# A change to a kernel

A Trainium2 kernel in Tile for eight cores. Each change is traced through the code before it is run; then its result is given, and at the end why.

## The reference

~~~python
import numpy as np
import jax
import jax.numpy as jnp
def _softmax(x, axis=-1):
    return jax.nn.softmax(x, axis=axis)
def _gelu(x):
    return jax.nn.gelu(x, approximate=True)
def _silu(x):
    return jax.nn.silu(x)
def _sigmoid(x):
    return jax.nn.sigmoid(x)
def _layernorm(x, axis=-1, eps=1e-05):
    m = jnp.mean(x, axis=axis, keepdims=True)
    v = jnp.var(x, axis=axis, keepdims=True)
    return (x - m) / jnp.sqrt(v + eps)
def _scatter_add(tgt, idx, src, axis=0):
    return tgt.at[idx].add(src)
def _segment_sum(src, seg, n):
    return jax.ops.segment_sum(src, seg, n)
kernel_name = 'mk_adj_resnorm_d2_adj_r2_6a0649'
def setup_float32(seed: int=0):
    np.random.seed(seed)
    _w = jnp.asarray
    def _rec_inputs():
        import jax
        import jax.numpy as jnp
        _gk = jax.random.key(0)
        x = -0.0002928 + 1 * jax.random.normal(jax.random.fold_in(_gk, 1), (2048, 256), jnp.float32)
        _a = jax.random.bernoulli(jax.random.fold_in(_gk, 2), 0.000976562, (2048, 2048))
        _a = jnp.logical_or(_a, jnp.swapaxes(_a, -1, -2))
        _a = jnp.logical_or(_a, jnp.eye(2048, dtype=bool))
        _af = _a.astype(jnp.float32)
        _af = _af * jax.random.uniform(jax.random.fold_in(_gk, 3), (2048, 2048), jnp.float32, 0.05, 5.41998)
        adj = _af
        return (x, adj)
    x, adj = _rec_inputs()
    def _L0_gnn_setup():
        import jax, jax.numpy as jnp
        import numpy as np
        N = 4096
        D = 256
        EPS = 1e-12
        key = jax.random.key(0)
        k1, k2 = jax.random.split(key)
        cur = jax.random.normal(k1, (N, D), dtype=jnp.float32)
        incidence_m = jax.random.normal(k2, (N, N), dtype=jnp.float32)
        return {'cur': cur, 'incidence_m': incidence_m}
    _L0_gnn_all = _L0_gnn_setup()
    _L0_gnn_in = {k: v for k, v in _L0_gnn_all.items() if k in ()}
    del _L0_gnn_all
    def _L1_gnn_setup():
        import jax, jax.numpy as jnp
        import numpy as np
        N = 3072
        D_IN = 256
        D_OUT = 256
        DENSITY = 0.005
        key = jax.random.key(0)
        ks = jax.random.split(key, 12)
        x = jax.random.normal(ks[0], (N, D_IN), dtype=jnp.float32)
        adj_a = (jax.random.uniform(ks[1], (N, N)) < DENSITY).astype(jnp.float32)
        adj_b = (jax.random.uniform(ks[2], (N, N)) < DENSITY).astype(jnp.float32)
        W_sa = jax.random.normal(ks[3], (D_IN, D_OUT), dtype=jnp.float32) * (1.414 / np.sqrt(D_IN + D_OUT))
        a_sa = jax.random.normal(ks[4], (1, 2 * D_OUT), dtype=jnp.float32) * (1.414 / np.sqrt(1 + 2 * D_OUT))
        stdv = 1.0 / np.sqrt(D_OUT)
        W_gcnb = jax.random.uniform(ks[5], (D_IN, D_OUT), minval=-stdv, maxval=stdv, dtype=jnp.float32)
        b_gcnb = jax.random.uniform(ks[6], (D_OUT,), minval=-stdv, maxval=stdv, dtype=jnp.float32)
        s = 1.0 / np.sqrt(2 * D_IN)
        Wa = jax.random.uniform(ks[7], (1, 2 * D_IN), minval=-s, maxval=s, dtype=jnp.float32)
        ba = jax.random.uniform(ks[8], (1,), minval=-s, maxval=s, dtype=jnp.float32)
        Wb = jax.random.uniform(ks[9], (1, 2 * D_IN), minval=-s, maxval=s, dtype=jnp.float32)
        bb = jax.random.uniform(ks[10], (1,), minval=-s, maxval=s, dtype=jnp.float32)
        return {'x': x, 'adj_a': adj_a, 'adj_b': adj_b, 'W_sa': W_sa, 'a_sa': a_sa, 'W_gcnb': W_gcnb, 'b_gcnb': b_gcnb, 'Wa': Wa, 'ba': ba, 'Wb': Wb, 'bb': bb}
    _L1_gnn_all = _L1_gnn_setup()
    _L1_gnn_in = {k: v for k, v in _L1_gnn_all.items() if k in ('W_sa', 'a_sa', 'W_gcnb', 'b_gcnb', 'Wa', 'ba', 'Wb', 'bb')}
    del _L1_gnn_all
    return {'x': x, 'adj': adj, 'L1_gnn_W_sa': _L1_gnn_in['W_sa'], 'L1_gnn_a_sa': _L1_gnn_in['a_sa'], 'L1_gnn_W_gcnb': _L1_gnn_in['W_gcnb'], 'L1_gnn_b_gcnb': _L1_gnn_in['b_gcnb'], 'L1_gnn_Wa': _L1_gnn_in['Wa'], 'L1_gnn_ba': _L1_gnn_in['ba'], 'L1_gnn_Wb': _L1_gnn_in['Wb'], 'L1_gnn_bb': _L1_gnn_in['bb']}
def reference_float32(x, adj, L1_gnn_W_sa, L1_gnn_a_sa, L1_gnn_W_gcnb, L1_gnn_b_gcnb, L1_gnn_Wa, L1_gnn_ba, L1_gnn_Wb, L1_gnn_bb):
    import jax
    import jax.numpy as jnp
    def _L0_gnn_ref(cur, incidence_m):
        import jax, jax.numpy as jnp
        import numpy as np
        N = 4096
        D = 256
        EPS = 1e-12
        mask = incidence_m > 0
        head = jax.lax.stop_gradient(mask.astype(incidence_m.dtype))
        head = head / jnp.maximum(jnp.sqrt(jnp.sum(head * head, axis=-1, keepdims=True)), EPS)
        inc = incidence_m + head
        edge_fea = inc @ cur
        edge_degree = jnp.sum(inc, axis=-1, keepdims=True)
        return edge_fea / edge_degree
    def _L1_gnn_ref(x, adj_a, adj_b, W_sa, a_sa, W_gcnb, b_gcnb, Wa, ba, Wb, bb):
        import jax, jax.numpy as jnp
        import numpy as np
        N = 3072
        D_IN = 256
        D_OUT = 256
        DENSITY = 0.005
        type_sum_a = adj_a @ x
        type_sum_b = adj_b @ x
        attn_a = jax.nn.sigmoid(jnp.concatenate([type_sum_a, x], axis=1) @ Wa.T + ba)
        attn_b = jax.nn.sigmoid(jnp.concatenate([type_sum_b, x], axis=1) @ Wb.T + bb)
        h = x @ W_sa
        Hd = h.shape[1]
        s_left = h @ a_sa[0, :Hd]
        s_right = h @ a_sa[0, Hd:]
        scores = s_left[:, None] + s_right[None, :]
        e = jnp.where(adj_a != 0, jnp.exp(-jax.nn.leaky_relu(scores, 0.01)), 0.0)
        attn = e / (jnp.sum(e, axis=1, keepdims=True) + 1e-05)
        x_a = attn @ h
        x_b = adj_b @ (x @ W_gcnb) + b_gcnb
        return jax.nn.sigmoid(attn_a * x_a + attn_b * x_b)
    x = _layernorm(x + _L0_gnn_ref(x, adj), axis=-1)
    x = _layernorm(x + _L1_gnn_ref(x, adj, adj, L1_gnn_W_sa, L1_gnn_a_sa, L1_gnn_W_gcnb, L1_gnn_b_gcnb, L1_gnn_Wa, L1_gnn_ba, L1_gnn_Wb, L1_gnn_bb), axis=-1)
    return x
_drawn_inputs = setup_float32
def setup_float32(seed=0):
    import zlib
    import numpy as np
    out = dict(_drawn_inputs(seed))
    spreads = {}
    factors = {'L1_gnn_a_sa': 2.986, 'L1_gnn_b_gcnb': 8.0}
    for name, (base, spread) in spreads.items():
        noise = np.random.default_rng([zlib.crc32(name.encode()), seed]).standard_normal(out[name].shape)
        drawn = base * np.exp(spread * noise) if base else spread * noise
        out[name] = jnp.asarray(drawn.astype(out[name].dtype))
    for name, factor in factors.items():
        out[name] = (out[name] * factor).astype(out[name].dtype)
    return out
def setup_inputs():
    return {k: jnp.asarray(v).astype(jnp.bfloat16) for k, v in setup_float32(0).items()}
def reference(**inputs):
    out = reference_float32(**{k: v.astype(jnp.float32) for k, v in inputs.items()})
    return jax.tree.map(lambda v: v.astype(jnp.bfloat16), out)
~~~

## The kernel

This version passes the check below.

~~~python
from concourse import bass, mybir
from concourse.libnrt import PhysicalAddress, get_dma_mask_from_physical, logical_to_physical_core_id
F32 = mybir.dt.float32
BF16 = mybir.dt.bfloat16
ALU = mybir.AluOpType
ACT = mybir.ActivationFunctionType
ENG = mybir.EngineType
PSUM = bass.MemoryType.PSUM
GROUPS = [list(range(8))]
BIG = 1e30
D = 256
PIECES = ((0, 0, 64), (0, 64, 128), (1, 0, 64), (1, 64, 128))
def input_shard_spec():
    return {"adj": (("core_a", "core_b", "hbm"), None)}
def kernel(tc, ins, outs):
    nc = tc.nc
    x, adj = ins["x"], ins["adj"]
    W_sa, a_sa = ins["L1_gnn_W_sa"], ins["L1_gnn_a_sa"]
    W_g, b_g = ins["L1_gnn_W_gcnb"], ins["L1_gnn_b_gcnb"]
    Wa, ba, Wb, bb = ins["L1_gnn_Wa"], ins["L1_gnn_ba"], ins["L1_gnn_Wb"], ins["L1_gnn_bb"]
    out = outs[0]
    V, S, G, T = nc.vector, nc.scalar, nc.gpsimd, nc.tensor
    AX = mybir.AxisListType.X
    with tc.tile_pool(name="c", bufs=1) as cp, tc.tile_pool(name="w", bufs=2) as wp, tc.tile_pool(
        name="ps", bufs=1, space=PSUM
    ) as pp, tc.manual_schedule(engines={ENG.PE, ENG.DVE, ENG.Activation, ENG.SP, ENG.Pool}):
        a0c = [cp.tile([128, 512], BF16, name=f"a0c{c}") for c in range(4)]
        a1h = [cp.tile([128, 1024], BF16, name=f"a1h{c}") for c in range(2)]
        a_nat = [[a[:] for a in a0c], [a1h[c // 2][:, (c % 2) * 512 : (c % 2 + 1) * 512] for c in range(4)]]
        m_nat = [[cp.tile([128, 512], BF16, name=f"m_nat{t}{c}") for c in range(4)] for t in range(2)]
        x_sb = [cp.tile([128, 4, 257], BF16, name=f"x_sb{c}") for c in range(4)]
        x_loc = cp.tile([128, 2, D], BF16, name="x_loc")
        wsa = cp.tile([128, 2, D], BF16, name="wsa")
        wsaT = cp.tile([128, 2, D], BF16, name="wsaT")
        wg = cp.tile([128, 2, 258], BF16, name="wg")
        wr2 = cp.tile([128, 2, 2], BF16, name="wr2")
        bg_row = cp.tile([1, 258], BF16, name="bg_row")
        a_row = cp.tile([1, 512], BF16, name="a_row")
        a_rep = cp.tile([128, 4, 128], BF16, name="a_rep")
        ones_m = cp.tile([128, 128], BF16, name="ones_m")
        ident = cp.tile([128, 128], BF16, name="ident")
        eps = cp.tile([128, 2], F32, name="eps")
        NH = cp.tile([128, 1], F32, name="NH")
        warm = cp.tile([128, 512], BF16, name="warm")
        dummy = cp.tile([128, 1], F32, name="dummy")
        at = cp.tile([128, 16, 256], BF16, name="at")
        nt = cp.tile([128, 16, 256], BF16, name="nt")
        edge = cp.tile([128, 16, 256], BF16, name="edge")
        eraw = cp.tile([128, 4, 2, 256], BF16, name="eraw")
        sl_sb = cp.tile([128, 256], F32, name="sl_sb")
        et = cp.tile([128, 16, 256], BF16, name="et")
        x1p = [cp.tile([128, 258], BF16, name=f"x1p{t}") for t in range(2)]
        x1a = [cp.tile([128, 8, 130], BF16, name=f"x1a{t}") for t in range(2)]
        x1b = [cp.tile([128, 8, 128], BF16, name=f"x1b{t}") for t in range(2)]
        x1t = cp.tile([128, 2, 256], BF16, name="x1t")
        sr = [cp.tile([128, 8, 1], F32, name=f"sr{t}") for t in range(2)]
        nsr = [cp.tile([128, 8, 1], F32, name=f"nsr{t}") for t in range(2)]
        msr = [cp.tile([128, 8, 1], F32, name=f"msr{t}") for t in range(2)]
        csr = [cp.tile([128, 8, 1], F32, name=f"csr{t}") for t in range(2)]
        th = cp.tile([128, 2, 2], F32, name="th")
        sg = cp.tile([128, 2, 2], F32, name="sg")
        isg = cp.tile([128, 2], F32, name="isg")
        den = cp.tile([128, 2], F32, name="den")
        ca = cp.tile([128, 2], F32, name="ca")
        wl_rep = cp.tile([128, 2, 128], BF16, name="wl_rep")
        pe = cp.tile([128, 2], F32, name="pe")
        uA = cp.tile([128, 2, 256], BF16, name="uA")
        hp = [cp.tile([128, 258], BF16, name=f"hp{t}") for t in range(2)]
        hg = [cp.tile([128, 8, 258], BF16, name=f"hg{t}") for t in range(2)]
        o_loc = [cp.tile([128, D], BF16, name=f"o_loc{t}") for t in range(2)]
        og = [cp.tile([128, 8, D], BF16, name=f"og{t}") for t in range(2)]
        V.memset(warm[:], 0.0)
        for c in range(4):
            V.memset(x_sb[c][:, :, 256:257], 1.0)
        V.memset(eps[:], 1e-5)
        V.memset(NH[:], -0.5)
        for t in range(2):
            V.memset(hp[t][:, 256:258], 1.0)
        V.memset(og[1][:], 0.0)
        xv = x.rearrange("(c q p) d -> c p q d", p=128, q=4)
        def load_a0(eng, c):
            eng.dma_start(a_nat[0][c], adj[0:128, c * 512 : (c + 1) * 512])
        def load_a1(eng, c):
            eng.dma_start(a1h[c][:], adj[128:256, c * 1024 : (c + 1) * 1024])
        def load_x(eng, c):
            eng.dma_start(x_sb[c][:, :, 0:256], xv[c])
        load_a0(nc.sync, 0)
        load_a0(S, 2)
        load_a0(nc.sync, 1)
        load_a0(S, 3)
        S.activation(dummy[:], eps[:, 0:1], ACT.Sqrt)
        load_a1(nc.sync, 0)
        load_a1(nc.sync, 1)
        load_x(nc.sync, 0)
        load_x(nc.sync, 1)
        nc.sync.dma_start(wsa[:], W_sa.rearrange("(k p) d -> p k d", p=128))
        load_x(nc.sync, 2)
        load_x(nc.sync, 3)
        pid = nc.sync.partition_id()
        nc.sync.dma_start(x_loc[:], x[bass.ds(pid * 256, 256), :].rearrange("(t p) d -> p t d", t=2))
        G.dma_start(a_row[:], a_sa[:, :])
        G.memset(ident[:], 1.0)
        G.affine_select(
            out=ident[:], in_=ident[:], pattern=[[1, 128]], compare_op=ALU.is_equal, fill=0.0, base=0,
            channel_multiplier=-1,
        )
        G.memset(ones_m[:], 1.0)
        G.memset(og[0][:], 0.0)
        coll = tc.collective(
            replica_groups=GROUPS,
            shared_outs=[x1a[0][:], x1b[0][:], x1a[1][:], x1b[1][:], hg[0][:], hg[1][:], og[0][:], og[1][:]], sems=10,
        )
        cc = coll.__enter__()
        nc.sync.dma_start(wg[:, :, 0:256], W_g.rearrange("(k p) d -> p k d", p=128))
        with nc.allow_non_contiguous_dma(reason="tiny"):
            for n, W in ((0, Wa), (1, Wb)):
                wv = W.rearrange("o (h k p) -> (o p) h k", p=128, k=2)
                nc.sync.dma_start(wg[:, :, 256 + n], wv[:, 0, :])
                nc.sync.dma_start(wr2[:, :, n], wv[:, 1, :])
            nc.sync.dma_start(bg_row[:, 0:256], b_g.rearrange("(o n) -> o n", o=1))
            nc.sync.dma_start(bg_row[:, 256:257], ba.rearrange("(o n) -> o n", o=1))
            nc.sync.dma_start(bg_row[:, 257:258], bb.rearrange("(o n) -> o n", o=1))
        def bank(name, n, dt=F32):
            return pp.tile([128, 512], dt, name=name, tag=f"b{n}")
        def warmup(n, w):
            for _ in range(n):
                T.matmul(w, warm[:, 0:128], warm[:, 0 : w.shape[-1]], start=True, stop=True, skip_group_check=True)
        trs, trs_at = {}, {}
        def a_tr(t, g, n, eng=S):
            tr = bank(f"tr{t}{g}", n)
            trs[t, g] = tr
            for q in range(4):
                T.matmul(
                    tr[:, q * 128 : (q + 1) * 128], a_nat[t][g][:, q * 128 : (q + 1) * 128], ident[:],
                    start=(q == 0), stop=(q == 3), skip_group_check=True,
                )
            js, sl = slice(4 * g, 4 * g + 4), slice(t * 128, (t + 1) * 128)
            trs_at[t, g] = lambda e: (e.copy if e is S else e.tensor_copy)(
                at[:, js, sl], tr[:].rearrange("p (q i) -> p q i", q=4)
            )
            if eng is not None:
                trs_at[t, g](eng)
        def m_tr(t, g, eng):
            tr = trs[t, g]
            for q in range(4):
                T.matmul(
                    tr[:, q * 128 : (q + 1) * 128], m_nat[t][g][:, q * 128 : (q + 1) * 128], dg[t][:],
                    start=False, stop=(q == 3), skip_group_check=True,
                )
            js, sl = slice(4 * g, 4 * g + 4), slice(t * 128, (t + 1) * 128)
            src = tr[:].rearrange("p (q i) -> p q i", q=4)
            if eng is S:
                S.copy(nt[:, js, sl], src)
            else:
                V.tensor_copy(nt[:, js, sl], src)
        def mm1(t, g):
            for q in range(4):
                j = 4 * g + q
                T.matmul(
                    acc[t][:, 0:257], nt[:, j, t * 128 : (t + 1) * 128], x_sb[g][:, q, :],
                    start=(j == 0), stop=(j == 15),
                )
        cn = [cp.tile([128, 4], F32, name=f"cn{t}") for t in range(2)]
        dg = [cp.tile([128, 128], BF16, name=f"dg{t}") for t in range(2)]
        rr = [cp.tile([128, 1], F32, name=f"rr{t}") for t in range(2)]
        def count(t, c):
            V.tensor_scalar(
                out=m_nat[t][c][:], in0=a_nat[t][c], scalar1=0.0, scalar2=0.0, op0=ALU.is_gt, op1=ALU.add,
                accum_out=cn[t][:, c : c + 1],
            )
        def ratio(t):
            cj = wp.tile([128, 4], F32, name="cj")
            cm = wp.tile([128, 1], F32, name="cm")
            V.tensor_scalar(
                out=cj[:], in0=cn[t][:], scalar1=2.5e-25, scalar2=0.0, op0=ALU.max, op1=ALU.add, accum_out=cm[:]
            )
            G.tensor_tensor(out=rr[t][:], in0=cm[:], in1=NH[:], op=ALU.pow)
        def diag(t):
            V.tensor_scalar(out=dg[t][:], in0=ident[:], scalar1=rr[t][:], scalar2=None, op0=ALU.mult)
        def big(t, g, eng=V):
            js, sl = slice(4 * g, 4 * g + 4), slice(t * 128, (t + 1) * 128)
            if g >= 2:
                eng.tensor_scalar(
                    out=edge[:, js, sl], in0=at[:, js, sl], scalar1=0.0, scalar2=None, op0=ALU.not_equal
                )
            else:
                eng.tensor_scalar(
                    out=edge[:, js, sl], in0=at[:, js, sl], scalar1=0.0, scalar2=BIG, op0=ALU.is_equal, op1=ALU.mult
                )
        def ln1(t, fill=()):
            fill = list(fill)
            w = wp.tile([128, D], F32, name="w")
            deg = acc[t][:, 256:257]
            V.scalar_tensor_tensor(
                out=w[:], in0=x_loc[:, t, :], scalar=deg, in1=acc[t][:, 0:256], op0=ALU.mult, op1=ALU.add
            )
            e2 = wp.tile([128, 1], F32, name="e2")
            V.tensor_scalar(out=e2[:], in0=deg, scalar1=deg, scalar2=1e-5, op0=ALU.mult, op1=ALU.mult)
            st = wp.tile([128, 6], F32, name="st")
            mv = wp.tile([128, 2], F32, name="mv")
            V.bn_stats(out=st[:], in_=w[:])
            if fill:
                fill.pop(0)()
            V.bn_aggr(out=mv[:], in_=st[:])
            sd = wp.tile([128, 1], F32, name="sd")
            S.activation(sd[:], mv[:, 1:2], ACT.Sqrt, bias=e2[:])
            dot = wp.tile([128, 1], F32, name="dot")
            junk = wp.tile([128, D], F32, name="junk")
            V.scalar_tensor_tensor(
                out=junk[:], in0=w[:], scalar=mv[:, 0:1], in1=mi[:, 0:256], op0=ALU.subtract, op1=ALU.mult,
                accum_out=dot[:],
            )
            rs = wp.tile([128, 1], F32, name="rs")
            V.reciprocal(rs[:], sd[:])
            V.tensor_scalar(out=x1p[t][:, 0:1], in0=dot[:], scalar1=rs[:], scalar2=None, op0=ALU.mult)
            V.tensor_scalar(
                out=x1p[t][:, 2:258], in0=w[:], scalar1=mv[:, 0:1], scalar2=rs[:], op0=ALU.subtract, op1=ALU.mult
            )
            V.scalar_tensor_tensor(
                out=x1p[t][:, 1:2], in0=dot[:], scalar=rs[:], in1=x1p[t][:, 0:1], op0=ALU.mult, op1=ALU.subtract
            )
        incs = {}
        def send(s, dst, src):
            incs[s] = incs.get(s, 0) + cc.remote_dma_broadcast_einops(
                dst, src, remote_sem=cc.sems[s], repeat="R p f -> S p R f"
            )
        def left_a(t):
            sl = slice(t * 128, (t + 1) * 128)
            tx = bank("tx", 5 if t == 0 else 4, BF16)
            for k in range(2):
                T.transpose(tx[:, k * 128 : (k + 1) * 128], x1p[t][:, 2 + k * 128 : 130 + k * 128], ident[:])
            (S.copy if t == 0 else V.tensor_copy)(x1t[:, :, sl], tx[:, 0:256].rearrange("p (k i) -> p k i", k=2))
        def left_b(t):
            for k in range(2):
                T.matmul(
                    sl_ps[:, t * 128 : (t + 1) * 128], wl_rep[:, k, :], x1t[:, k, t * 128 : (t + 1) * 128],
                    start=(k == 0), stop=(k == 1), skip_group_check=True,
                )
        def left_c(t):
            S.copy(sl_sb[:, t * 128 : (t + 1) * 128], sl_ps[:, t * 128 : (t + 1) * 128])
        wps = bank("wps", 0)
        warmup(4, wps[:])
        warmup(1, wps[:, 0:128])
        arp = bank("arp", 0)
        for g in (0, 2, 1, 3):
            a_tr(0, g, 1 + g)
            count(0, g)
        ratio(0)
        for b in range(4):
            T.matmul(
                arp[:, b * 128 : (b + 1) * 128], a_row[0:1, b * 128 : (b + 1) * 128], ones_m[0:1, :],
                start=(b == 0), stop=(b == 3), skip_group_check=True,
            )
        S.copy(a_rep[:], arp[:].rearrange("p (q i) -> p q i", q=4))
        count(1, 0)
        diag(0)
        big(0, 0, G)
        a_tr(1, 0, 6, eng=None)
        a_tr(1, 1, 5, eng=None)
        count(1, 1)
        count(1, 2)
        a_tr(1, 2, 7, eng=None)
        m_tr(0, 0, S)
        m_tr(0, 1, V)
        m_tr(0, 2, S)
        m_tr(0, 3, S)
        count(1, 3)
        ratio(1)
        big(0, 1, G)
        acc = [bank("acc0", 0), None]
        mm1(0, 0)
        a_tr(1, 3, 1, eng=None)
        wtp = bank("wtp", 2, BF16)
        for b in range(2):
            for k in range(2):
                T.transpose(
                    wtp[:, (2 * b + k) * 128 : (2 * b + k + 1) * 128], wsa[:, k, b * 128 : (b + 1) * 128], ident[:]
                )
        trs_at[1, 0](V)
        diag(1)
        trs_at[1, 1](V)
        S.copy(wsaT[:], wtp[:].rearrange("p (b d) -> p b d", b=2))
        trs_at[1, 2](S)
        trs_at[1, 3](S)
        big(1, 0, G)
        mm1(0, 1)
        mm1(0, 2)
        big(0, 2)
        m_tr(1, 0, V)
        mm1(0, 3)
        mi = bank("mi", 3)
        for b in range(2):
            T.matmul(mi[:, 0:256], a_rep[:, 2 + b, :], wsaT[:, b, :], start=(b == 0), stop=(b == 1))
        m_tr(1, 1, S)
        m_tr(1, 2, S)
        ln1(0)
        m_tr(1, 3, S)
        big(0, 3)
        big(1, 1)
        big(1, 2)
        big(1, 3)
        acc[1] = bank("acc1", 6)
        mm1(1, 0)
        mm1(1, 1)
        mm1(1, 2)
        mm1(1, 3)
        send(0, x1a[0][:], x1p[0][:, 0:130])
        send(1, x1b[0][:], x1p[0][:, 130:258])
        def project(t):
            ph = bank("ph", 2)
            for k in range(2):
                T.matmul(
                    ph[:, 0:256], x1t[:, k, t * 128 : (t + 1) * 128], wsa[:, k, :], start=(k == 0), stop=(k == 1)
                )
            S.copy(hp[t][:, 0:256], ph[:, 0:256])
            send(3 * t + 2, hg[t][:], hp[t][:])
        left_a(0)
        wlp = bank("wlp", 4)
        for k in range(2):
            for b in range(2):
                T.matmul(
                    wlp[:, k * 128 : (k + 1) * 128], wsaT[:, b, k * 128 : (k + 1) * 128], a_rep[:, b, :],
                    start=(b == 0), stop=(b == 1),
                )
        S.copy(wl_rep[:], wlp[:, 0:256].rearrange("p (k d) -> p k d", k=2))
        project(0)
        sl_ps = bank("sl_ps", 5)
        left_b(0)
        fbs = [bank("fb0", 1), bank("fb1", 7)]
        for t in range(2):
            T.matmul(fbs[t][:, 0:258], ones_m[0:1, :], bg_row[:], start=True, stop=False, skip_group_check=True)
        UA = bank("UA", 0)
        def xs(t, r, k):
            return x1a[t][:, r, 2:130] if k == 0 else x1b[t][:, r, :]
        def mma(t, k):
            for r in range(8):
                T.matmul(
                    UA[:, k * 256 : (k + 1) * 256], xs(t, r, k), at[:, 2 * r + t, :],
                    start=(t == 0 and r == 0 and k == 0), stop=(t == 1 and r == 7), skip_group_check=True,
                )
        opened = set()
        def mme(t, h, rs, stop=False):
            for r in rs:
                T.matmul(
                    UE[h][:, 0:257], et[:, 2 * r + t, h * 128 : (h + 1) * 128], hg[t][:, r, 0:257],
                    start=h not in opened, stop=stop and r == rs[-1], skip_group_check=True,
                )
                opened.add(h)
        def escale(t):
            G.tensor_tensor(out=sr[t][:], in0=x1a[t][:, :, 0:1], in1=x1a[t][:, :, 1:2], op=ALU.add)
            G.tensor_scalar(out=msr[t][:], in0=sr[t][:], scalar1=-1.0, scalar2=None, op0=ALU.mult)
            G.tensor_scalar(out=csr[t][:], in0=sr[t][:], scalar1=1.0 / 0.99, scalar2=None, op0=ALU.mult)
            G.tensor_scalar(out=nsr[t][:], in0=sr[t][:], scalar1=-0.01, scalar2=None, op0=ALU.mult)
        def escore(t, r):
            j = 2 * r + t
            sc = wp.tile([128, 256], F32, name="sc", bufs=4)
            V.scalar_tensor_tensor(
                out=sc[:], in0=sl_sb[:], scalar=sr[t][:, r, :], in1=edge[:, j, :], op0=ALU.add, op1=ALU.max
            )
            S.activation(et[:, j, :], sc[:], ACT.Exp, bias=nsr[t][:, r, :], scale=-0.99)
        def escore2(t, r):
            sc = wp.tile([128, 2, 256], F32, name="sc2", bufs=3)
            for q in range(2):
                V.tensor_scalar(
                    out=sc[:, q, :], in0=sl_sb[:], scalar1=msr[t][:, r + q, :], scalar2=csr[t][:, r + q, :],
                    op0=ALU.max, op1=ALU.add,
                )
            er = eraw[:, 2 * t + r // 2 - 2, :, :]
            S.activation(er, sc[:], ACT.Exp, scale=-0.99)
            js = slice(2 * r + t, 2 * r + t + 3, 2)
            G.tensor_tensor(out=et[:, js, :], in0=er, in1=edge[:, js, :], op=ALU.mult)
        for i, ap in ((0, x1a[0]), (1, x1b[0]), (2, hg[0])):
            cc.wait_inc(cc.sems[i], incs[i], acquire=[ap[:]])
        mma(0, 0)
        escale(0)
        ln1(1)
        left_c(0)
        S.activation(dummy[:], eps[:, 0:1], ACT.Exp)
        send(3, x1a[1][:], x1p[1][:, 0:130])
        send(4, x1b[1][:], x1p[1][:, 130:258])
        left_a(1)
        for r in range(2):
            T.matmul(
                UA[:, 256:512], xs(0, r, 1), at[:, 2 * r, :], start=False, stop=False, skip_group_check=True,
            )
        left_b(1)
        left_c(1)
        project(1)
        for i, ap in ((3, x1a[1]), (4, x1b[1]), (5, hg[1])):
            cc.wait_inc(cc.sems[i], incs[i], acquire=[ap[:]])
        escale(1)
        for r in range(2, 8):
            T.matmul(
                UA[:, 256:512], xs(0, r, 1), at[:, 2 * r, :], start=False, stop=False, skip_group_check=True,
            )
        escore2(0, 4)
        slc = bank("slc", 3)
        for t in range(2):
            for k in range(2):
                T.matmul(
                    slc[:, t : t + 1], x1t[:, k, t * 128 : (t + 1) * 128], wl_rep[:, k, 0:1],
                    start=(t == 0 and k == 0), stop=(k == 1), skip_group_check=True,
                )
        S.activation(pe[:], slc[:, 0:2], ACT.Exp, scale=0.01)
        for t in range(2):
            for k in range(2):
                T.matmul(
                    fbs[t][:, 256:258], x1t[:, k, t * 128 : (t + 1) * 128], wr2[:, k, :], start=False, stop=False,
                    skip_group_check=True,
                )
        mma(1, 0)
        mma(1, 1)
        UE = [bank("UE0", 6), bank("UE1", 4)]
        escore2(0, 6)
        for r in range(4):
            escore(0, r)
            if r == 1:
                S.copy(uA[:], UA[:].rearrange("p (k i) -> p k i", k=2))
        escore2(1, 4)
        escore2(1, 6)
        mme(0, 0, (4, 5, 0, 1))
        mme(0, 1, (4, 5, 0, 1))
        for t in range(2):
            sl = slice(t * 128, (t + 1) * 128)
            for k in range(2):
                T.matmul(
                    fbs[t][:, 0:258], uA[:, k, sl], wg[:, k, :], start=False, stop=(k == 1), skip_group_check=True
                )
            S.activation(th[:, t, :], fbs[t][:, 256:258], ACT.Tanh, scale=0.5)
        mme(0, 0, (2, 3, 6, 7))
        mme(0, 1, (2, 3, 6, 7))
        escore(1, 0)
        escore(1, 1)
        escore(1, 2)
        escore(1, 3)
        V.tensor_scalar(out=pe[:], in0=pe[:], scalar1=1e-5, scalar2=None, op0=ALU.mult)
        V.tensor_scalar(out=sg[:], in0=th[:], scalar1=0.5, scalar2=0.5, op0=ALU.mult, op1=ALU.add)
        t1s = []
        for t in range(2):
            t1 = wp.tile([128, D], F32, name="t1")
            V.tensor_scalar(out=t1[:], in0=fbs[t][:, 0:256], scalar1=sg[:, t, 1:2], scalar2=None, op0=ALU.mult)
            t1s.append(t1)
        V.reciprocal(isg[:], sg[:, :, 0])
        mme(1, 0, (4, 5))
        mme(1, 1, (4, 5))
        mme(1, 0, (0, 1))
        mme(1, 1, (0, 1))
        mme(1, 0, (2, 6, 7, 3), stop=True)
        mme(1, 1, (2, 6, 7, 3), stop=True)
        y2s, mvs, rss = [None, None], [None, None], [None, None]
        def weight(t):
            V.scalar_tensor_tensor(
                out=den[:, t : t + 1], in0=UE[t][:, 256:257], scalar=pe[:, t : t + 1], in1=isg[:, t : t + 1],
                op0=ALU.add, op1=ALU.mult,
            )
            V.reciprocal(ca[:, t : t + 1], den[:, t : t + 1])
        def mix(t):
            t2 = wp.tile([128, D], F32, name="t2")
            V.scalar_tensor_tensor(
                out=t2[:], in0=UE[t][:, 0:256], scalar=ca[:, t : t + 1], in1=t1s[t][:], op0=ALU.mult, op1=ALU.add
            )
            t3 = wp.tile([128, D], F32, name="t3")
            S.activation(t3[:], t2[:], ACT.Tanh, scale=0.5)
            y2s[t] = t3
        def residual(t):
            y2 = wp.tile([128, D], F32, name="y2")
            V.scalar_tensor_tensor(
                out=y2[:], in0=y2s[t][:], scalar=0.5, in1=x1p[t][:, 2:258], op0=ALU.mult, op1=ALU.add
            )
            y2s[t] = y2
        def moments(t):
            st = wp.tile([128, 6], F32, name="st2")
            mvs[t] = wp.tile([128, 2], F32, name="mv2")
            V.bn_stats(out=st[:], in_=y2s[t][:])
            V.bn_aggr(out=mvs[t][:], in_=st[:])
            rss[t] = wp.tile([128, 1], F32, name="rs2")
            if t == 0:
                v = wp.tile([128, 1], F32, name="v2")
                V.tensor_scalar(out=v[:], in0=mvs[t][:, 1:2], scalar1=1e-5, scalar2=None, op0=ALU.add)
                G.tensor_tensor(out=rss[t][:], in0=v[:], in1=NH[:], op=ALU.pow)
            else:
                sd = wp.tile([128, 1], F32, name="sd2")
                S.activation(sd[:], mvs[t][:, 1:2], ACT.Sqrt, bias=eps[:, 0:1])
                def late():
                    V.reciprocal(rss[t][:], sd[:])
                return late
        def finish(t):
            V.tensor_scalar(
                out=o_loc[t][:], in0=y2s[t][:], scalar1=mvs[t][:, 0:1], scalar2=rss[t][:], op0=ALU.subtract,
                op1=ALU.mult,
            )
        weight(0)
        mix(0)
        weight(1)
        residual(0)
        mix(1)
        S.activation(dummy[:], eps[:, 0:1], ACT.Sqrt)
        moments(0)
        residual(1)
        late = moments(1)
        finish(0)
        late()
        finish(1)
        for arm in tc.SwitchCoreId([ENG.Pool]):
            me = arm.logical % 8
            dst = logical_to_physical_core_id(arm.logical - me, arm.node_id_4, trn_type="TRN2")
            pa = PhysicalAddress.from_phys(dst, node_id=arm.node_id_4)
            mask = get_dma_mask_from_physical(arm.pa.phys % 128, dst)
            for i, (t, lo, hi) in enumerate(PIECES):
                cc.remote_dma(
                    og[t][lo:hi, me, :], o_loc[t][lo:hi, :], remote_sem=cc.sems[6 + i], pid=pa.pnc,
                    routing_id=pa.rid, dma_engine_mask=mask,
                )
            if me == 0:
                total = 0
                for r in range(8):
                    src = logical_to_physical_core_id(arm.logical - me + r, arm.node_id_4, trn_type="TRN2")
                    total += bin(get_dma_mask_from_physical(src, dst)).count("1")
                for i, (t, lo, hi) in enumerate(PIECES):
                    cc.wait_inc(cc.sems[6 + i], total, acquire=[og[t][lo:hi]])
        coll.__exit__(None, None, None)
        ov = out.rearrange("(r t p) d -> t p r d", p=128, t=2)
        for t, lo, hi in PIECES:
            nc.sync.dma_start(ov[t][lo:hi], og[t][lo:hi])
~~~

## The check

Each version is built for the chip and then run in the instruction-level simulator with its race detector on. The run must end, and the outputs must be finite and agree with the reference within bounds. A version can fail by a data race, a semaphore race, a deadlock, NaN or inf, wrong values, a read of memory that it has not written, or a refusal by the build. The simulator fills memory that was never written with NaN and refuses most reads of bytes that still belong to an earlier tile. Tile gives a tile its slot at its first write; tiles of one tag take their slots in the order in which the code first writes them, while other ready work may be reordered; a deadlock over slots is found when the kernel is built.

## Change 1, to the kernel above

~~~diff
--- before.py
+++ after.py
@@ -54,9 +54,8 @@
         x1b = [cp.tile([128, 8, 128], BF16, name=f"x1b{t}") for t in range(2)]
         x1t = cp.tile([128, 2, 256], BF16, name="x1t")
         sr = [cp.tile([128, 8, 1], F32, name=f"sr{t}") for t in range(2)]
-        nsr = [cp.tile([128, 8, 1], F32, name=f"nsr{t}") for t in range(2)]
-        msr = [cp.tile([128, 8, 1], F32, name=f"msr{t}") for t in range(2)]
-        csr = [cp.tile([128, 8, 1], F32, name=f"csr{t}") for t in range(2)]
+        msr = [cp.tile([128, 3, 8], F32, name=f"msr{t}") for t in range(2)]
+        kmul = cp.tile([128, 3, 8], F32, name="kmul")
         th = cp.tile([128, 2, 2], F32, name="th")
         sg = cp.tile([128, 2, 2], F32, name="sg")
         isg = cp.tile([128, 2], F32, name="isg")
@@ -74,6 +73,8 @@
             V.memset(x_sb[c][:, :, 256:257], 1.0)
         V.memset(eps[:], 1e-5)
         V.memset(NH[:], -0.5)
+        for i, v in enumerate((-1.0, 1.0 / 0.99, -0.01)):
+            V.memset(kmul[:, i, :], v)
         for t in range(2):
             V.memset(hp[t][:, 256:258], 1.0)
         V.memset(og[1][:], 0.0)
@@ -212,10 +213,15 @@
             )
             rs = wp.tile([128, 1], F32, name="rs")
             V.reciprocal(rs[:], sd[:])
-            V.tensor_scalar(out=x1p[t][:, 0:1], in0=dot[:], scalar1=rs[:], scalar2=None, op0=ALU.mult)
+            def high():
+                V.tensor_scalar(out=x1p[t][:, 0:1], in0=dot[:], scalar1=rs[:], scalar2=None, op0=ALU.mult)
+            if t == 0:
+                high()
             V.tensor_scalar(
                 out=x1p[t][:, 2:258], in0=w[:], scalar1=mv[:, 0:1], scalar2=rs[:], op0=ALU.subtract, op1=ALU.mult
             )
+            if t == 1:
+                high()
             V.scalar_tensor_tensor(
                 out=x1p[t][:, 1:2], in0=dot[:], scalar=rs[:], in1=x1p[t][:, 0:1], op0=ALU.mult, op1=ALU.subtract
             )
@@ -296,9 +302,6 @@
         ln1(0)
         m_tr(1, 3, S)
         big(0, 3)
-        big(1, 1)
-        big(1, 2)
-        big(1, 3)
         acc[1] = bank("acc1", 6)
         mm1(1, 0)
         mm1(1, 1)
@@ -348,21 +351,22 @@
                 opened.add(h)
         def escale(t):
             G.tensor_tensor(out=sr[t][:], in0=x1a[t][:, :, 0:1], in1=x1a[t][:, :, 1:2], op=ALU.add)
-            G.tensor_scalar(out=msr[t][:], in0=sr[t][:], scalar1=-1.0, scalar2=None, op0=ALU.mult)
-            G.tensor_scalar(out=csr[t][:], in0=sr[t][:], scalar1=1.0 / 0.99, scalar2=None, op0=ALU.mult)
-            G.tensor_scalar(out=nsr[t][:], in0=sr[t][:], scalar1=-0.01, scalar2=None, op0=ALU.mult)
+            G.tensor_tensor(
+                out=msr[t][:], in0=kmul[:], in1=sr[t][:].rearrange("p r o -> p o r").to_broadcast([128, 3, 8]),
+                op=ALU.mult,
+            )
         def escore(t, r):
             j = 2 * r + t
             sc = wp.tile([128, 256], F32, name="sc", bufs=4)
             V.scalar_tensor_tensor(
                 out=sc[:], in0=sl_sb[:], scalar=sr[t][:, r, :], in1=edge[:, j, :], op0=ALU.add, op1=ALU.max
             )
-            S.activation(et[:, j, :], sc[:], ACT.Exp, bias=nsr[t][:, r, :], scale=-0.99)
+            S.activation(et[:, j, :], sc[:], ACT.Exp, bias=msr[t][:, 2, r : r + 1], scale=-0.99)
         def escore2(t, r):
             sc = wp.tile([128, 2, 256], F32, name="sc2", bufs=3)
             for q in range(2):
                 V.tensor_scalar(
-                    out=sc[:, q, :], in0=sl_sb[:], scalar1=msr[t][:, r + q, :], scalar2=csr[t][:, r + q, :],
+                    out=sc[:, q, :], in0=sl_sb[:], scalar1=msr[t][:, 0, r + q : r + q + 1], scalar2=msr[t][:, 1, r + q : r + q + 1],
                     op0=ALU.max, op1=ALU.add,
                 )
             er = eraw[:, 2 * t + r // 2 - 2, :, :]
@@ -378,22 +382,24 @@
         S.activation(dummy[:], eps[:, 0:1], ACT.Exp)
         send(3, x1a[1][:], x1p[1][:, 0:130])
         send(4, x1b[1][:], x1p[1][:, 130:258])
+        def mma_k1(rs):
+            for r in rs:
+                T.matmul(
+                    UA[:, 256:512], xs(0, r, 1), at[:, 2 * r, :], start=False, stop=False, skip_group_check=True,
+                )
         left_a(1)
-        for r in range(2):
-            T.matmul(
-                UA[:, 256:512], xs(0, r, 1), at[:, 2 * r, :], start=False, stop=False, skip_group_check=True,
-            )
+        mma_k1(range(0, 3))
+        big(1, 1)
+        big(1, 2)
+        big(1, 3)
         left_b(1)
         left_c(1)
         project(1)
         for i, ap in ((3, x1a[1]), (4, x1b[1]), (5, hg[1])):
             cc.wait_inc(cc.sems[i], incs[i], acquire=[ap[:]])
         escale(1)
-        for r in range(2, 8):
-            T.matmul(
-                UA[:, 256:512], xs(0, r, 1), at[:, 2 * r, :], start=False, stop=False, skip_group_check=True,
-            )
-        escore2(0, 4)
+        mma_k1(range(3, 8))
+        escore(0, 0)
         slc = bank("slc", 3)
         for t in range(2):
             for k in range(2):
@@ -401,7 +407,6 @@
                     slc[:, t : t + 1], x1t[:, k, t * 128 : (t + 1) * 128], wl_rep[:, k, 0:1],
                     start=(t == 0 and k == 0), stop=(k == 1), skip_group_check=True,
                 )
-        S.activation(pe[:], slc[:, 0:2], ACT.Exp, scale=0.01)
         for t in range(2):
             for k in range(2):
                 T.matmul(
@@ -411,25 +416,29 @@
         mma(1, 0)
         mma(1, 1)
         UE = [bank("UE0", 6), bank("UE1", 4)]
+        escore2(0, 4)
         escore2(0, 6)
-        for r in range(4):
-            escore(0, r)
-            if r == 1:
-                S.copy(uA[:], UA[:].rearrange("p (k i) -> p k i", k=2))
+        escore(0, 1)
+        S.activation(pe[:], slc[:, 0:2], ACT.Exp, scale=0.01)
         escore2(1, 4)
         escore2(1, 6)
-        mme(0, 0, (4, 5, 0, 1))
-        mme(0, 1, (4, 5, 0, 1))
+        escore(0, 2)
+        S.copy(uA[:], UA[:].rearrange("p (k i) -> p k i", k=2))
+        escore(0, 3)
+        mme(0, 0, (0, 4, 5, 1))
+        mme(0, 1, (0, 4, 5, 1))
+        mme(0, 0, (6, 7))
         for t in range(2):
             sl = slice(t * 128, (t + 1) * 128)
             for k in range(2):
                 T.matmul(
                     fbs[t][:, 0:258], uA[:, k, sl], wg[:, k, :], start=False, stop=(k == 1), skip_group_check=True
                 )
+        mme(0, 0, (2, 3))
+        mme(0, 1, (6, 7, 2, 3))
+        escore(1, 0)
+        for t in range(2):
             S.activation(th[:, t, :], fbs[t][:, 256:258], ACT.Tanh, scale=0.5)
-        mme(0, 0, (2, 3, 6, 7))
-        mme(0, 1, (2, 3, 6, 7))
-        escore(1, 0)
         escore(1, 1)
         escore(1, 2)
         escore(1, 3)
@@ -440,27 +449,28 @@
             t1 = wp.tile([128, D], F32, name="t1")
             V.tensor_scalar(out=t1[:], in0=fbs[t][:, 0:256], scalar1=sg[:, t, 1:2], scalar2=None, op0=ALU.mult)
             t1s.append(t1)
-        V.reciprocal(isg[:], sg[:, :, 0])
+        V.tensor_scalar(out=isg[:], in0=sg[:, :, 0], scalar1=1e-30, scalar2=None, op0=ALU.max)
+        V.reciprocal(isg[:], isg[:])
         mme(1, 0, (4, 5))
         mme(1, 1, (4, 5))
-        mme(1, 0, (0, 1))
-        mme(1, 1, (0, 1))
-        mme(1, 0, (2, 6, 7, 3), stop=True)
-        mme(1, 1, (2, 6, 7, 3), stop=True)
+        mme(1, 0, (6, 7, 0, 1, 2, 3), stop=True)
+        mme(1, 1, (6, 7, 0, 1, 2, 3), stop=True)
         y2s, mvs, rss = [None, None], [None, None], [None, None]
         def weight(t):
             V.scalar_tensor_tensor(
                 out=den[:, t : t + 1], in0=UE[t][:, 256:257], scalar=pe[:, t : t + 1], in1=isg[:, t : t + 1],
                 op0=ALU.add, op1=ALU.mult,
             )
-            V.reciprocal(ca[:, t : t + 1], den[:, t : t + 1])
         def mix(t):
             t2 = wp.tile([128, D], F32, name="t2")
             V.scalar_tensor_tensor(
-                out=t2[:], in0=UE[t][:, 0:256], scalar=ca[:, t : t + 1], in1=t1s[t][:], op0=ALU.mult, op1=ALU.add
-            )
+                out=t2[:], in0=t1s[t][:], scalar=den[:, t : t + 1], in1=UE[t][:, 0:256], op0=ALU.mult, op1=ALU.add
+            )
+            y2s[t] = t2
+        def gate(t):
+            V.reciprocal(ca[:, t : t + 1], den[:, t : t + 1])
             t3 = wp.tile([128, D], F32, name="t3")
-            S.activation(t3[:], t2[:], ACT.Tanh, scale=0.5)
+            S.activation(t3[:], y2s[t][:], ACT.Tanh, scale=ca[:, t : t + 1])
             y2s[t] = t3
         def residual(t):
             y2 = wp.tile([128, D], F32, name="y2")
@@ -472,6 +482,8 @@
             st = wp.tile([128, 6], F32, name="st2")
             mvs[t] = wp.tile([128, 2], F32, name="mv2")
             V.bn_stats(out=st[:], in_=y2s[t][:])
+            if t == 1:
+                finish(0)
             V.bn_aggr(out=mvs[t][:], in_=st[:])
             rss[t] = wp.tile([128, 1], F32, name="rs2")
             if t == 0:
@@ -492,14 +504,14 @@
         weight(0)
         mix(0)
         weight(1)
+        gate(0)
+        mix(1)
+        gate(1)
+        S.activation(dummy[:], eps[:, 0:1], ACT.Sqrt)
         residual(0)
-        mix(1)
-        S.activation(dummy[:], eps[:, 0:1], ACT.Sqrt)
         moments(0)
         residual(1)
-        late = moments(1)
-        finish(0)
-        late()
+        moments(1)()
         finish(1)
         for arm in tc.SwitchCoreId([ENG.Pool]):
             me = arm.logical % 8
~~~

### Trace

1. Hunks in order.
 - `nsr`, `msr`, `csr` (each `[128,8,1]`) become one `msr[t]` `[128,3,8]`, plus a constant tile `kmul` `[128,3,8]`.
 - Three V memsets fill the rows of `kmul`.
 - `ln1` moves the write of `x1p[1][:,0:1]` behind the wide write, for t=1 only.
 - `big(1,1..3)` move from before `mm1(1,·)` to after `left_a(1)`; buffers `at`, `edge`.
 - `escale` drops three G scalings for one broadcast multiply; `escore` and `escore2` take new indices.
 - The `UA[:,256:512]` matmuls for t=0 are split 3+5 instead of 2+6.
 - The escore order changes, `pe`'s Exp and the `uA` copy move, and the mme order changes (banks b6, b4, b3, b0).
 - `th` moves behind `escore(1,0)`.
 - `isg` gets a max with 1e-30.
 - `weight`, `mix` and the new `gate` rewrite the gating algebra.
 - `finish(0)` moves into `moments(1)`, and the tail order changes.

2. Are all three rows of `kmul` written before use? The loop `for i, v in enumerate((-1.0, 1.0 / 0.99, -0.01))` writes i=0, 1, 2 over 8 columns each, which is the whole tile. The G read in `escale(0)` comes much later, and Tile tracks the dependency. Its other operand is `sr` `[128,8,1]`, rearranged to `[128,1,8]` and broadcast to `[128,3,8]`. All operands lie in SBUF, so GpSimd may read them.

3. Do the new indices name the right factors? Row 0 is -sr, row 1 is sr/0.99 and row 2 is -0.01·sr.
 - `escore` uses row 2 as bias: exp(-0.99·max(s, edge) - 0.01·sr), as before.
 - `escore2` at r=4, q=0 uses `msr[t][:, 0, 4:5]` as the max operand and `msr[t][:, 1, 4:5]` as the addend: -0.99·(max(sl,-sr) + sr/0.99), the old expression.
 - At r=6, q=1 the slice is 7:8, the last column.
 Values are unchanged.

4. `ln1(1)`: the third instruction reads `x1p[t][:, 0:1]`, and `high()` stands before it in both branches. `rs` and `dot` are written earlier. The sends of `x1p[1][:,0:130]` come after `ln1(1)` in the code. This hunk alters no value.

5. Is `edge` complete for t=1 before any score reads it? `escore(0,0)` reads `edge[:,0,:]` over all 256 columns. Columns 128:256 of j=0..3 come from `big(1,0,G)`, which did not move. `big(1,1)` covers j=4..7, first read by `escore(0,2)` with j=4. `big(1,2)` and `big(1,3)` cover j=8..15, first read by `escore2(0,4)`. All are issued before `escale(1)`, ahead of every score. Their source `at` is filled by `trs_at[1,·]` long before.

6. UA: `mma(0,0)` starts bank b0 at r=0, k=0, which clears the written-bits for the whole bank. The k=1 half then has clear bits, so r=0 overwrites and r=1..7 add. Ranges 0..2 and 3..7 cover all eight. The matmuls of `mma(1,·)` add to both halves, and the `uA` copy follows them.

7. Could the moved readers lock slots?
 - `slc` takes tag b3 after `mi`, whose last reader is `ln1(1)`, already issued on V.
 - `UE0` takes b6 after `acc[1]`, also released by `ln1(1)`. `UE1` takes b4 after tx of t=1, read by V.
 - `sc` (4 slots) and `sc2` (3 slots) are written on V in the same order in which S reads them: (0,0), pair (0,4), pair (0,6), (0,1), pair (1,4), pair (1,6), (0,2), (0,3), (1,0) and so on. The S instructions between them (`pe`, the `uA` copy, the two `th`) wait only on earlier PE work. The `uA` copy waits for `mma(1,1)`, which needs no score. The `th` activations wait for the fbs matmuls. On PE these stand behind mme of r=0, 4, 5, 1, 6, 7, all produced by earlier S and G work.
 No cycle appears.

8. Does mme still cover each r once? For t=0, h=0: (0,4,5,1), (6,7), (2,3), eight values. For h=1: (0,4,5,1), (6,7,2,3), eight. For t=1: (4,5) plus (6,7,0,1,2,3), eight, with stop at the end. `opened` gives a single start per bank. The sums are complete.

9. Tail order: `finish(0)` inside `moments(1)` is called after `moments(0)` has set `mvs[0]` and `rss[0]`, and the function is defined before the call. `moments(1)()` runs `late`, then `finish(1)` reads `rss[1]`. The tags t2, t3 and y2 each have two slots for two tiles. `scale=ca[:, t : t + 1]` is a `[128,1]` operand; the Trainium skill (ScalarE: Activation LUTs) allows scale as a per-partition pointer.

10. Why the clamp on `isg`? If `th` saturates to -1, sg is 0 and the old `isg` would be inf. In the new `mix` that would put an inf into t1·den. With 1e-30, isg is at most 1e30 and den stays finite for the moderate row sums that the exponent form gives, so NaN is not expected here.

11. Is the gating algebra the same? Write S = UE sum + pe, g = sg0, so den = S/g.
 - Old: ca = g/S; t2 = UE·ca + t1 = z, where z is the reference's sigmoid argument; t3 = tanh(0.5·z).
 - New: `out=t2[:], in0=t1s[t][:], scalar=den..., in1=UE[t][:, 0:256]` gives t1·den + UE = z·den. Then `V.reciprocal(ca..., den...)` gives ca = 1/den, and `S.activation(t3[:], y2s[t][:], ACT.Tanh, scale=ca[:, t : t + 1])` gives tanh(z).
 The `scale=0.5` has gone. Might it have been folded in elsewhere? `sg` is still th·0.5+0.5, t1 is still fbs·sg1, `isg` is 1/max(sg0, 1e-30) with no 2, `pe` keeps 1e-5, and `weight` multiplies by `isg` alone. Nothing carries the factor.

12. What does that do to the output? sigmoid(z) = 0.5 + 0.5·tanh(z/2). `residual` still forms `0.5·t3 + x1`, and the constant 0.5 is removed by the layernorm. The kernel now computes sigmoid(2z). At z=1, 0.5·tanh(0.5)=0.231 against 0.5·tanh(1)=0.381, an error of 0.15 beside an x1 of unit spread. The argument is not small: b_gcnb is scaled by 8 to ±0.5, and adj entries reach 5.42 over about five neighbours per row, so |z| near 1 is common. The final layernorm rescales a row but does not undo this elementwise change.

13. Weighing: scheduling, slots, PSUM starts and new operands all close. One fault is certain on every schedule: the half lost from the tanh argument in `gate`. The values stay finite, so the forecast is a mismatch with the reference. The remaining doubt is how loose the bound is, since errors of about 0.1 sit on outputs of size about 1.

Verdict before the run: it gives wrong values (chance of passing: 6 in 100).

### Result

The version gave wrong values.

~~~text
AssertionError: relative error 8.243810e-02 > 2e-2
assert 0.08243810474664852 < 0.02
~~~

## Trying a fix

Steps 11 and 12 found it: the relative error 8.243810e-02 against 2e-2 follows from `scale=ca[:, t : t + 1]` in `gate`, which replaced `scale=0.5`. The repair must halve `ca` yet keep `ca` times `y2s[t]`'s sum consistent: double `isg`, halve `t1`.

~~~diff
--- before.py
+++ after.py
@@ -448,7 +448,9 @@
         for t in range(2):
             t1 = wp.tile([128, D], F32, name="t1")
-            V.tensor_scalar(out=t1[:], in0=fbs[t][:, 0:256], scalar1=sg[:, t, 1:2], scalar2=None, op0=ALU.mult)
+            V.tensor_scalar(
+                out=t1[:], in0=fbs[t][:, 0:256], scalar1=sg[:, t, 1:2], scalar2=0.5, op0=ALU.mult, op1=ALU.mult
+            )
             t1s.append(t1)
-        V.tensor_scalar(out=isg[:], in0=sg[:, :, 0], scalar1=1e-30, scalar2=None, op0=ALU.max)
+        V.tensor_scalar(out=isg[:], in0=sg[:, :, 0], scalar1=0.5, scalar2=1e-30, op0=ALU.mult, op1=ALU.max)
         V.reciprocal(isg[:], isg[:])
         mme(1, 0, (4, 5))
~~~

With `isg` = 2/g, `den` is 2S/g. The product of the halved `t1` and the doubled `den` is unchanged, so `mix` still gives UE plus t1·S/g, and `ca` = g/(2S) makes the tanh argument z/2. No instruction, tile or dependency is added; `e2` already mixes a pointer scalar with an immediate. The clamp keeps `isg` at 1e30 or less. The remaining risk is a second numeric difference that the larger error hid. Chance of passing: 93 in 100.

The patched version passed the check.

The run confirms that the values now agree within the bound; it was not run on a chip. The patch cures the fault: the tanh argument is z/2 again. It adds no instruction or wait and gives up no part of the change. The clamp now acts on half of `sg`. Multiplying `ca` by 0.5 before `gate`'s activation would be another place, at one more instruction per t. The two edits, to `t1` and to `isg`, were tested only together.

## Why change 1 failed

The deciding rule is the identity sigmoid(z) = 0.5 + 0.5·tanh(z/2), together with the form `func(scale * in + bias)` that the Trainium skill (ScalarE: Activation LUTs) gives. The product of `scale` and the input must be z/2. Before the change, `t2` held z itself and the constant `scale=0.5` supplied the half. A chip would compute the same wrong formula (not run).

The trace in hindsight. Step 11 decided it by following the factor through `t1`, `den`, `ca` and `t3` and finding that "Nothing carries the factor". Step 12 recounts correctly: 0.231 against 0.381, a gap of 0.15 at z=1, and about five nonzeros per row. The coverage counts in steps 6 and 8 and the score order in step 7 also hold.

Step 10 rested on an estimate, "for the moderate row sums", and step 12 on "|z| near 1 is common". The result settles the doubt left in step 13 about how loose the bound is: the error is about four times the bound. The patched version passed with only the factor restored, so the check showed no second fault behind it.

To carry over. When a constant scale on an activation is replaced by a per-partition operand, as with `scale=0.5` becoming `scale=ca[:, t : t + 1]`, write out the full product before and after and find which line now carries the constant.
